# A change to a kernel

A Trainium2 kernel in raw Bass. Each change is traced through the code before it is run; then its result is given, and at the end why.

## The inputs

From the reference program:

~~~python
kernel_name = 'mk_decoder_preln_d1_seqx_r4_ae3bd0'
~~~

The reference program's inputs, by name, type and shape:

~~~text
x: float32 [8, 256, 256]
ctx_1024: float32 [8, 77, 256]
mask_BxSxS2_bk1: bool [8, 256, 77]
L0_attn_W_q: float32 [256, 256]
L0_attn_W_k: float32 [256, 256]
L0_attn_W_v: float32 [256, 256]
L0_attn_W_o: float32 [256, 256]
L0_xattn_W_Q: float32 [256, 1024]
L0_xattn_W_K: float32 [256, 1024]
L0_xattn_W_V: float32 [256, 1024]
L0_xattn_W_O: float32 [1024, 256]
L0_ffn_W_fc: float32 [1024, 256]
L0_ffn_b_fc: float32 [1024]
L0_ffn_A_fc: float32 [16, 256]
L0_ffn_B_fc: float32 [1024, 16]
L0_ffn_W_proj: float32 [256, 1024]
L0_ffn_b_proj: float32 [256]
L0_ffn_A_proj: float32 [16, 1024]
L0_ffn_B_proj: float32 [256, 16]
~~~

## The kernel

This version passes the check below. Parts that the changes do not touch are left out, as marked.

~~~python
from contextlib import ExitStack
import numpy as np
import concourse.bass as bass
from concourse import mybir
P = 128
F32 = mybir.dt.float32
F32R = mybir.dt.float32r
BF16 = mybir.dt.bfloat16
U8 = mybir.dt.uint8
ALU = mybir.AluOpType
ACT = mybir.ActivationFunctionType
AX_X = mybir.AxisListType.X
# ... lines 13 to 18 left out
def decoder_layer(nc, x, ctxT, mask, wqT, wkT, wvT, woT, wQ, wK, wV, wO, wfcT, bfc, Afc, BfcT,
                  wpjT, bpj, Apj, BpjT, cos, sin, out):
    NB, T, D = x.shape
    QT = T // P
    KD = D // P
    H = 16
    DH = D // H
    HH = H // 2
    HI = DH // 2
# ... lines 28 to 36 left out
    STK = 3 * DH
    SX = STK + 2
    SCALE = float(DH) ** -0.5
    XSCALE = float(DX) ** -0.5
    with ExitStack() as ctx:
        def sb(name, shape, dt=F32):
            return ctx.enter_context(nc.sbuf_tensor(name, shape, dt))
        def sem(name):
            return ctx.enter_context(nc.semaphore(name))
        bank = ctx.enter_context(nc.psum_tensor("banks", [P, 8, 512], F32))
# ... lines 47 to 70 left out
        xaT = pair("xaT", [P, KD, T])
        rot = sb("rot", [P, 2, 2, T])
        rot_s = pair("rot_s", [P, 2, 2, T])
# ... lines 74 to 77 left out
        q_stack = sb("q_stack", [P, HH, T], F32R)
        k_stack = sb("k_stack", [P, HH, T], F32R)
# ... lines 80 to 103 left out
        c2 = pair("c2", [P, 2, T])
        LOAD = KD * XD
        work = sb("work", [P, max(2 * LOAD, 4 * T + 16 * S2 + 3 * QT * D)])
        o = 4 * T
        p2T = work[0:S2, 0:o].rearrange("p (h t) -> p h t", t=T)
        gl = work[:, 0:o].rearrange("p (r a t) -> p r a t", r=2, t=T)
# ... lines 110 to 114 left out
        NS = NB * S2
# ... lines 116 to 126 left out
        VR = len(v_stage)
        wmax = sb("wmax", [P, 2])
# ... lines 129 to 134 stand in the diff
        raw_ld = [sem(f"raw{r}_ld") for r in range(2)] + [sem(f"raw{r}_reld") for r in range(2)]
        w_hi, w_lo = sem("w_hi"), sem("w_lo")
        kx_ps, kx_hi, kx_lo, kx_st = sem("kx_ps"), sem("kx_hi"), sem("kx_lo"), sem("kx_st")
        vx_ps, vx_ok, vx_st = sem("vx_ps"), sem("vx_ok"), [sem(f"vx_st{r}") for r in range(VR)]
        lora_up_ld, lora_down_ld, lora_ps = sem("lora_up_ld"), sem("lora_down_ld"), sem("lora_ps")
        wmax_ok, wmax_all, wstep = sem("wmax_ok"), sem("wmax_all"), sem("wstep")
        waited_sp, waited_dve, waited_pool = sem("waited_sp"), sem("waited_dve"), sem("waited_pool")
        x_ld, xres_ld = sem("x_ld"), sem("xres_ld")
        lna_st, lna_mv, lna_rs, xn_a_ok = sem("lna_st"), sem("lna_mv"), sem("lna_rs"), sem("xn_a_ok")
# ... lines 144 to 150 stand in the diff
        u_ok, ut_ps, rca_ok, att_ok = sem("u_ok"), sem("ut_ps"), sem("rca_ok"), sem("att_ok")
        atT_ps, att_hi, att_lo = sem("atT_ps"), sem("att_hi"), sem("att_lo")
        lna_ve, lnb_ve = sem("lna_ve"), sem("lnb_ve")
        o_ps, x1_ok = sem("o_ps"), sem("x1_ok")
        lnb_st, lnb_mv, lnb_rs, xn_b_ok = sem("lnb_st"), sem("lnb_mv"), sem("lnb_rs"), sem("xn_b_ok")
        xbT_ps, xbT_hi, xbT_lo = sem("xbT_ps"), sem("xbT_hi"), sem("xbT_lo")
        mask_ld, mask_ok, k2_ld, v2_ld = sem("mask_ld"), sem("mask_ok"), sem("k2_ld"), sem("v2_ld")
        q2_ps, q2_hi, q2_lo = sem("q2_ps"), sem("q2_hi"), sem("q2_lo")
        s2_ps, mx2_ok, sub_ok, e2_ok = sem("s2_ps"), sem("mx2_ok"), sem("sub_ok"), sem("e2_ok")
        sm2_ok, rc2_ok, nrm_ok = sem("sm2_ok"), sem("rc2_ok"), sem("nrm_ok")
        t2_ps, p2T_ok, c2_ps, c2_hi, c2_lo = (sem(n) for n in ("t2_ps", "p2T_ok", "c2_ps", "c2_hi", "c2_lo"))
        o2_ps, x2_ok, x2b_ok = sem("o2_ps"), sem("x2_ok"), sem("x2b_ok")
        fc_ps, gl_ok, hid_hi, hid_lo = sem("fc_ps"), sem("gl_ok"), sem("hid_hi"), sem("hid_lo")
        y_ps, y_ok, y_st = sem("y_ps"), sem("y_ok"), sem("y_st")
        def shifted_banks(a, g):
            ring = (0,) if isinstance(a, int) and a == 0 else (0, 5)
            return len(ring), ring[g % len(ring)]
        def elements(first, step):
            def run(eng):
# ... lines 170 to 173 left out
                    step(i, i - 1, i + 1, i + 2)
                step(NB - 2, NB - 3, NB - 1, None)
# ... lines 176 to 182 stand in the diff
                    [v.rearrange("p k n -> p (k n)") for v in wk2],
                    [v[:, 0:KD * NS] for v in k2]] + [
# ... lines 185 to 190 left out
        def load_raw(eng, k, *views):
            if k >= 2:
                eng.wait_ge(w_lo, k - 1)
# ... lines 194 to 197 left out
        def rows(w):
            return w.rearrange("(k p) n -> p k n", p=P)
        @block.sync
        def _(sp):
            sp.dma_start(x_in[:], x[0].rearrange("(q p) d -> p q d", p=P)).then_inc(x_ld, 16)
            load_raw(sp, QKV_W, *[(tiles(QKV_W, 3 * D)[:, :, j * D:(j + 1) * D], rows(w))
                              for j, w in enumerate((wqT, wkT, wvT))])
            load_raw(sp, WK_W, (tiles(WK_W, XD), rows(wK)))
            sp.dma_start(cos_t[:], cos).then_inc(const_ld, 16)
            sp.dma_start(sin_t[:], sin).then_inc(const_ld, 16)
            sp.dma_start(bfc_t[:], bfc).then_inc(const_ld, 16)
            sp.dma_start(bpj_t[:], bpj.broadcast_to([P, D])).then_inc(const_ld, 16)
            def load_x(n):
# ... lines 211 to 231 stand in the diff
                    sp.wait_ge(k2_zero, 1)
                sp.wait_ge(mask_ok, b)
                sp.sem_inc(waited_sp, 1)
                sp.dma_start(mask_u8[:], mask[b].rearrange("(q p) s -> p q s", p=P)).then_inc(mask_ld, 16)
                sp.wait_ge(s2_ps, 4 * b)
                sp.sem_inc(waited_sp, 1)
                for piece in range(2):
                    for p in range(2):
                        dst = k2[piece][64 * p:64 * p + DX, 0:XM * PAIR].bitcast(F32)
                        sp.dma_start(
                            dst.rearrange("p (m a s) -> p m a s", a=2, s=S2)[:, :, p, :],
                            k2_dram[piece, 64 * p:64 * p + DX].rearrange("p m (b s) -> p m b s", s=S2)[:, :, b, :]
                        ).then_inc(k2_ld, 16)
            def context_values(b):
                if isinstance(b, int) and b == 0:
                    for r in range(VR):
                        sp.wait_ge(vx_st[r], V_STORES[r])
                    sp.wait_ge(lora_ps, 2)
                sp.wait_ge(c2_ps, 4 * b)
                sp.sem_inc(waited_sp, 1)
# ... lines 252 to 259 stand in the diff
                    sp.dma_start(x_res[:], x[a].rearrange("(q p) d -> p q d", p=P)).then_inc(xres_ld, 16)
# ... lines 261 to 274 stand in the diff
            pool.memset(ident[:], 0.0)
            pool.memset(causal_qk[:], 0.0).then_inc(const_ok, 1)
# ... lines 277 to 286 left out
            pool.memset(v_aug[:, :, :, DH:DH + 1], 1.0).then_inc(const_ok, 1)
            pool.memset(k_stack[:].bitcast(F32), 1.0).then_inc(const_ok, 1)
# ... lines 289 to 292 left out
            def start_b():
                def store_keys(c):
                    m, count = K_GROUPS[c]
                    pool.wait_ge(kx_lo, 2 * (m + count))
                    for piece in range(2):
                        pool.dma_start(k2_dram[piece, :, m:m + count, :],
                                       k_stage[c][piece][:, 0:count].bitcast(F32)).then_inc(kx_st, 16)
# ... lines 300 to 303 left out
                load_raw(pool, WO_W, (tiles(WO_W, D), rows(woT)))
                pool.dma_start(x2[0:R, 0, :], Afc).then_inc(lora_up_ld, 16)
                pool.dma_start(lora_b, BfcT).then_inc(lora_up_ld, 16)
                load_raw(pool, WO2_W, (tiles(WO2_W, D), rows(wO)))
                load_raw(pool, FC_W, (tiles(FC_W, F), rows(wfcT)))
# ... lines 309 to 321 left out
                pool.dma_start(v2[0:R, :], Apj).then_inc(lora_down_ld, 16)
                load_raw(pool, WQ_W, (tiles(WQ_W, XD), rows(wQ)))
# ... lines 324 to 335 stand in the diff
                pool.wait_ge(ve_ok, n + 1)
                pool.tensor_tensor(rs[:], rs[:], half_a[:], ALU.pow).then_inc(rs_ok, 1)
# ... lines 338 to 342 left out
            def causal(a, g):
                pool.wait_ge(p_ok, HH * a + g + 1)
                pool.sem_inc(waited_pool, 1)
# ... lines 346 to 356 left out
                last.then_inc(x2b_ok, 1)
            def first():
# ... lines 359 to 374 stand in the diff
                    causal(a, 0)
                    causal(a, 1)
# ... lines 377 to 381 left out
                if M:
                    inverse_deviation(rs_a, lna_ve, lna_rs, m)
                if A:
                    for g in range(4, HH):
                        causal(a, g)
                if B:
# ... lines 388 to 396 stand in the diff
                    pool.wait_ge(y_ok, b + 1)
                    pool.dma_start(out[b].rearrange("(q p) d -> p q d", p=P), y).then_inc(y_st, 16)
# ... lines 399 to 401 left out
        def _(pe):
# ... lines 403 to 408 left out
            def keys(m):
                if m == 0:
                    pe.wait_ge(w_lo, CTX_W + 1)
                for half in range(2):
# ... lines 413 to 415 left out
                    for k in range(KD):
                        mm = product(bank[:, 3 + n % 4, 0:HS], both(wk2, slice(None), k, slice(m * P, m * P + P)),
# ... lines 418 to 420 left out
            def values2(t):
                if t == 0:
                    pe.wait_ge(w_lo, WV_W + 1)
                    pe.wait_ge(kx_lo, 2 * XM)
                rows = min(P, NS - t * P)
                for half in range(2):
# ... lines 427 to 429 left out
                    for k in range(KD):
                        mm = product(bank[0:rows, 3 + n % 4, :], both(ctx_s, slice(None), k, slice(t * P, t * P + rows)),
# ... lines 432 to 434 left out
            def lora_up():
                pe.wait_ge(vx_ok, 2 * VT)
                pe.wait_ge(lora_up_ld, 16 * 2)
                for k in range(KD):
                    for half in range(2):
                        mm = pe.matmul(bank[:, 3 + 2 * k + half, :], x2[0:R, 0, k * P:(k + 1) * P],
                                       lora_b[:, half * 512:(half + 1) * 512], start=True, stop=True)
                mm.then_inc(lora_ps, 1)
            def lora_down():
                pe.wait_ge(lora_down_ld, 16 * 2)
                pe.wait_ge(wstep, 6)
                for m in range(FM):
                    mm = pe.matmul(bank[:, 3 + m // 2, (m % 2) * D:(m % 2 + 1) * D], v2[0:R, m * P:(m + 1) * P],
                                   x2[0:R, 1, :], start=True, stop=True)
# ... lines 449 to 466 stand in the diff
                                     both(wqkv, slice(None), k, slice(w * D + j * P, w * D + (j + 1) * P)),
                                     both(xaT, slice(None), k), k == 0, k == KD - 1)
                mm.then_inc(qk_ps, 1)
            def project_v(a):
                pe.wait_ge(trig, 2 * a + 1)
                for q in range(QT):
                    for k in range(KD):
# ... lines 474 to 483 stand in the diff
                    pe.wait_ge(v_ok, a + 1)
                    pe.wait_ge(s_max, H * a + 1)
                else:
                    pe.wait_ge(s_max, H * a + 2 * g - 1)
                banks = ((2 * g) % 3, (2 * g + 1) % 3)
                for bk in banks:
                    pe.matmul(bank[:, bk, P:3 * P], ident_bf[:], causal_qk[:].rearrange("p a n -> p (a n)"),
                              start=True, stop=False, skip_group_check=True)
                for q in (1, 0):
                    for p in range(2):
                        rows = slice(64 * p, 64 * p + STK)
                        keys_q = (q + 1) * P
                        mm = pe.matmul(halves(banks[p])[:, 1 - q, 0:keys_q], q_stack[rows, g, q * P:(q + 1) * P],
                                       k_stack[rows, g, 0:keys_q], start=False, stop=(q == 0), skip_group_check=True)
                mm.then_inc(s_ps, 1)
            def transpose_max(a):
                pe.wait_ge(m_split, 3 * a + 3)
                for q in range(QT):
                    mm = pe.transpose(bank[0:32, 0, q * P:(q + 1) * P],
                                      mneg_s[:, 1 - q].rearrange("p a c h -> p (a c h)").bitcast(F32), ident[:])
                mm.then_inc(mT_ps, 1)
            def shifted(a, g):
                if g == 0:
                    pe.wait_ge(shift_ld, 16 * 2 * (a + 1))
                ring, bk = shifted_banks(a, g)
                if g >= ring:
                    pe.wait_ge(p_ok, HH * a + g + 1 - ring)
                for k in (1, 0):
                    for p in range(2):
                        rows = slice(64 * p, 64 * p + SX)
                        mm = pe.matmul(halves(bk + p)[:, 1 - k, k * P:T], k_stack[rows, g, k * P:(k + 1) * P],
                                       q_stack[rows, g, k * P:T], start=(k == 1), stop=(k == 0), skip_group_check=True)
                mm.then_inc(st_ps, 1)
            def weigh(a, g):
                pe.wait_ge(causal_ok, HH * a + 2 * g + 2)
                if g == 0:
                    pe.wait_ge(v_ok, a + 1)
                if g == 2:
                    pe.wait_ge(u_ok, 2 * a + 1)
# ... lines 523 to 529 left out
                mm.then_inc(pv_ps, 1)
            def turn_a(a):
                pe.wait_ge(u_ok, 2 * a + 2)
# ... lines 533 to 535 left out
                mm.then_inc(ut_ps, 1)
            def turn_back_a(a):
                pe.wait_ge(att_ok, a + 1)
# ... lines 539 to 551 left out
            def transpose_b(b, n):
                pe.wait_ge(xn_b_ok, 2 * b + n + 1)
                for k in range(KD):
                    for q in range(QT):
                        mm = pe.transpose(bank[:, 7 * n, k * T + q * P:k * T + (q + 1) * P],
                                          xn_b[:, q, k * P:(k + 1) * P], ident[:])
                mm.then_inc(xbT_ps, 1)
            def queries(b, g):
                if g == 0:
                    pe.wait_ge(xbT_hi, 2 * b + 1)
                    pe.wait_ge(xbT_lo, 2 * b + 1)
                    pe.wait_ge(gl_ok, 4 * b)
                for c in range(2):
                    m = 2 * g + c
                    for k in range(KD):
                        mm = product(halves(3 + g)[:, c, :], both(wq2, slice(None), k, slice(m * P, (m + 1) * P)),
                                     both(xbT, slice(None), k), k == 0, k == KD - 1)
                mm.then_inc(q2_ps, 1)
# ... lines 570 to 621 left out
            def hidden(b, g):
                if g == 0:
                    pe.wait_ge(xbT_hi, 2 * b + 2)
                    pe.wait_ge(xbT_lo, 2 * b + 2)
                    pe.wait_ge(c2_lo, 4 * b + 4)
                for c in range(2):
                    m = 2 * g + c
                    for k in range(KD):
                        mm = product(halves(3 + g)[:, c, :], both(wfc, slice(None), k, slice(m * P, (m + 1) * P)),
                                     both(xbT, slice(None), k), k == 0, k == KD - 1)
                mm.then_inc(fc_ps, 1)
            def project_down(b, g):
                pe.wait_ge(hid_lo, 4 * b + g + 1)
                for c in range(2):
                    m = 2 * g + c
                    for q in range(QT):
                        mm = product(halves(7)[:, q, :], both(hid, slice(None), m, slice(q * P, (q + 1) * P)),
                                     both(wpj, slice(None), m), m == 0 and q == 0, m == FM - 1,
                                     skip_group_check=True)
                if g == 3:
                    mm.then_inc(y_ps, 1)
            def first():
                pe.wait_ge(const_ok, 7)
                transpose_a(0)
                pe.wait_ge(w_lo, QKV_W + 1)
# ... lines 647 to 655 stand in the diff
                    queries(b, 3)
                if A and not B:
# ... lines 658 to 707 stand in the diff
                if A:
# ... lines 709 to 716 stand in the diff
                    output2(b, 3)
# ... lines 718 to 725 stand in the diff
                    transpose_b(b, 1)
                if A:
# ... lines 728 to 733 left out
                if B:
                    hidden(b, 0)
# ... lines 736 to 738 left out
                    weigh(a, 3)
                if B:
# ... lines 741 to 769 stand in the diff
            def split_hi(k):
                act.wait_ge(raw_sem[k], raw_count[k])
                if k == WQ_W:
                    act.wait_ge(vx_ps, 2 * VT)
                if k == WO2_W:
                    act.wait_ge(kx_st, 16 * 2 * len(K_GROUPS))
                if k == FC_W:
                    act.wait_ge(wstep, 6)
                if k == PJ_W:
                    act.wait_ge(wstep, 12)
                act.activation(split_to[k][0], raw_of[k], ACT.Copy).then_inc(w_hi, 1)
            def keys(m):
                for half in range(2):
                    n = 2 * m + half
                    act.wait_ge(kx_ps, n + 1)
                    act.activation(k_stage[m // KG][0][:, m % KG, half * HS:(half + 1) * HS], bank[:, 3 + n % 4, 0:HS],
                                   ACT.Copy).then_inc(kx_hi, 1)
# ... lines 787 to 793 stand in the diff
                    n = 2 * t + half
                    act.wait_ge(vx_ps, n + 1)
                    act.activation(v_stage[t % VR][0:rows, half * 512:(half + 1) * 512], bank[0:rows, 3 + n % 4, :],
                                   ACT.Copy).then_inc(vx_ok, 1)
            def copy(dst, src, done):
                act.activation(dst, src, ACT.Copy).then_inc(done, 1)
# ... lines 800 to 823 stand in the diff
                else:
                    act.wait_ge(pv_ps, 4 * a + g // 2 - 1)
                bk = shifted_banks(a, g)[1]
# ... lines 827 to 836 stand in the diff
            def attention_hi(a):
                act.wait_ge(atT_ps, a + 1)
                copy(attn_s[0].rearrange("p k t -> p (k t)"), bank[:, 0, :], att_hi)
            def xbT_part(b, n):
                act.wait_ge(xbT_ps, 2 * b + n + 1)
                act.wait_ge(fc_ps if n == 0 else q2_ps, 4 * b + 4 * n)
                copy(xbT[0][:].rearrange("p k t -> p (k t)"), bank[:, 7 * n, :], xbT_hi)
            def queries(b, g):
                act.wait_ge(q2_ps, 4 * b + g + 1)
                if g == 0:
                    act.wait_ge(y_ps, b)
                copy(q2[0][:, 2 * g:2 * g + 2], halves(3 + g), q2_hi)
# ... lines 849 to 851 left out
            def probabilities2(b, g):
# ... lines 853 to 857 left out
                copy(p2T.rearrange("p (c a) t -> p c (a t)", c=2), bank[0:S2, 5:7, :], p2T_ok)
            def context_hi(b, g):
                act.wait_ge(c2_ps, 4 * b + g + 1)
                act.wait_ge(o2_ps, 4 * b + g)
                copy(c2[0][:], halves(5), c2_hi)
            def hidden(b, g):
                act.wait_ge(fc_ps, 4 * b + g + 1)
                if g == 0:
                    act.wait_ge(c2_ps, 4 * b + 4)
                    act.wait_ge(s2_ps, 4 * b + 4)
                if g >= 2:
                    act.wait_ge(hid_lo, 4 * b + g - 1)
                for c in range(2):
                    m = 2 * g + c
                    last = act.activation(gl[:, g % 2, c, :], halves(3 + g)[:, c, :], ACT.Gelu,
                                          bias=bfc_t[:, m:m + 1])
                last.then_inc(gl_ok, 1)
                act.wait_ge(gl_ok, 4 * b + g + 1)
                copy(hid[0][:, 2 * g:2 * g + 2], gl[:, g % 2], hid_hi)
            def first():
# ... lines 878 to 893 stand in the diff
                    probabilities2(b, 0)
# ... lines 895 to 901 left out
                if A and not B:
                    for pr in range(XM // 2):
                        keys(pr)
                    split_hi(WV_W)
                    split_hi(WO_W)
# ... lines 907 to 912 left out
                if A:
# ... lines 914 to 961 stand in the diff
            def split_lo(k):
                dve.wait_ge(w_hi, k + 1)
                dve.tensor_tensor(split_to[k][1], raw_of[k], split_to[k][0].bitcast(F32),
                                  ALU.subtract).then_inc(w_lo, 1)
# ... lines 966 to 989 left out
            def keys(m):
                for half in range(2):
# ... lines 992 to 994 left out
                    dve.tensor_tensor(lo, bank[:, 3 + n % 4, 0:HS], hi.bitcast(F32), ALU.subtract).then_inc(kx_lo, 1)
            def statistics(src, st, mv, rs, sems, ve_ok, n):
# ... lines 997 to 1001 left out
                dve.sem_inc(waited_dve, 1)
# ... lines 1003 to 1014 left out
            def low(dst, src, hi, done):
                dve.tensor_tensor(dst, src, hi.bitcast(F32), ALU.subtract).then_inc(done, 1)
# ... lines 1017 to 1021 left out
            def norm_a(a):
                dve.wait_ge(xaT_ps, a)
# ... lines 1024 to 1036 stand in the diff
                    last = dve.tensor_tensor(dst, halves(2 - w),
                                             table[:].rearrange("p t -> p () t").broadcast_to([P, 2, T]), ALU.mult)
                last.then_inc(trig, 1)
            def maxima(a, h):
                if h % 2 == 0:
                    dve.wait_ge(s_ps, HH * a + h // 2 + 1)
                if h == 0:
                    dve.wait_ge(m_split, 3 * a)
                dve.tensor_reduce(mneg[:, :, h % 2, h // 2], bank[:, h % 3, 0:3 * P].rearrange("p (c n) -> p c n", n=P),
                                  AX_X, ALU.max, negate=True).then_inc(s_max, 1)
            def split_max(a):
                dve.wait_ge(s_max, H * a + H)
# ... lines 1049 to 1053 left out
                low(mneg_s[:, :, :, 1, :], mneg[:, 1:3], mneg_s[:, :, :, 0, :], m_split)
            def attention(a):
                dve.wait_ge(ut_ps, a + 1)
                u = bank[:, 0:QT, :].rearrange("p q (h e) -> p q h e", h=H)
                dve.reciprocal(rc_a[:], u[:, :, :, DH]).then_inc(rca_ok, 1)
                dve.wait_ge(rca_ok, a + 1)
                for q in range(QT):
                    last = dve.tensor_tensor(attn[:, q, :].rearrange("p (h d) -> p h d", h=H), u[:, q, :, 0:DH],
                                             rc_a[:, q].rearrange("p h -> p h ()").broadcast_to([P, H, DH]), ALU.mult)
                last.then_inc(att_ok, 1)
# ... lines 1064 to 1085 left out
            def xbT_part(b, n):
                dve.wait_ge(xbT_hi, 2 * b + n + 1)
                low(xbT[1][:].rearrange("p k t -> p (k t)"), bank[:, 7 * n, :],
                    xbT[0][:].rearrange("p k t -> p (k t)"), xbT_lo)
            def queries(b, g):
                dve.wait_ge(q2_hi, 4 * b + g + 1)
                low(q2[1][:, 2 * g:2 * g + 2], halves(3 + g), q2[0][:, 2 * g:2 * g + 2], q2_lo)
# ... lines 1093 to 1111 left out
            def context_lo(b, g):
                dve.wait_ge(c2_hi, 4 * b + g + 1)
                low(c2[1][:], halves(5), c2[0][:], c2_lo)
# ... lines 1115 to 1118 left out
            def hidden_lo(b, g):
                dve.wait_ge(hid_hi, 4 * b + g + 1)
                low(hid[1][:, 2 * g:2 * g + 2], gl[:, g % 2], hid[0][:, 2 * g:2 * g + 2], hid_lo)
# ... lines 1122 to 1126 left out
            def first():
                statistics_a(0)
                norm_a(0)
                xaT_part(0)
                split_lo(QKV_W)
# ... lines 1132 to 1143 stand in the diff
                    softmax2(b, 0)
                if A and not B:
                    for pr in range(XM // 2):
                        keys(pr)
                    split_lo(WV_W)
                    split_lo(WO_W)
# ... lines 1150 to 1155 left out
                if B:
                    sums2(b, 0)
                    queries(b, 3)
# ... lines 1159 to 1200 left out
                if A:
                    maxima(a, 15)
# ... lines 1203 to 1210 stand in the diff
                    norm_b(b, 1)
                    xbT_part(b, 1)
                if A and not B:
                    add_lora(0, FC_W)
                    split_lo(WO2_W)
                    split_lo(FC_W)
                if M:
                    statistics_a(m)
                    norm_a(m)
                if A and not B:
                    split_lo(WQ_W)
                    largest(1, PJ_W)
                    scale(1, PJ_W)
# ... lines 1224 to 1251 stand in the diff
IN_ORDER = ["x", "ctxT", "mask", "wqT", "wkT", "wvT", "woT", "wQ", "wK", "wV", "wO", "wfcT", "bfc", "Afc", "BfcT",
            "wpjT", "bpj", "Apj", "BpjT", "cos", "sin"]
def rotary_tables(tokens, head_width, repeat):
# ... lines 1255 to 1261 stand in the diff
           L0_ffn_W_proj, L0_ffn_b_proj, L0_ffn_A_proj, L0_ffn_B_proj):
    import concourse.bacc as bacc
    from concourse.bass_utils import run_bass_kernel_spmd
    H = 16
    nb, tokens, d = x.shape
# ... lines 1267 to 1274 stand in the diff
        "mask": np.asarray(mask_BxSxS2_bk1),
        "wqT": rotary_order(L0_attn_W_q), "wkT": rotary_order(L0_attn_W_k),
        "wvT": np.asarray(L0_attn_W_v).T, "woT": np.asarray(L0_attn_W_o).T,
        "wQ": L0_xattn_W_Q, "wK": L0_xattn_W_K, "wV": L0_xattn_W_V, "wO": L0_xattn_W_O,
        "wfcT": np.asarray(L0_ffn_W_fc).T, "bfc": np.asarray(L0_ffn_b_fc).reshape(f // P, P).T,
        "Afc": L0_ffn_A_fc, "BfcT": np.asarray(L0_ffn_B_fc).T,
        "wpjT": np.asarray(L0_ffn_W_proj).T, "bpj": np.asarray(L0_ffn_b_proj).reshape(1, d),
        "Apj": L0_ffn_A_proj, "BpjT": np.asarray(L0_ffn_B_proj).T, "cos": cos, "sin": sin,
# ... lines 1283 to 1285 left out
    for name in IN_ORDER:
        a = np.ascontiguousarray(laid[name])
        arrays[f"in_{name}"] = a
        args.append(nc.dram_tensor(f"in_{name}", a.shape, mybir.dt.from_np(a.dtype), kind="ExternalInput").ap())
    out = nc.dram_tensor("out_y", x.shape, F32, kind="ExternalOutput").ap()
# ... lines 1291 to 1293 left out
~~~

## The check

Each version is built for the chip and then run in the instruction-level simulator with its race detector on. The run must end, and the outputs must be finite and agree with the reference within bounds. A version can fail by a data race, a semaphore race, a deadlock, NaN or inf, wrong values, a read of memory that it has not written, or a refusal by the build. The simulator fills memory that was never written with NaN and refuses most reads of bytes that still belong to an earlier tile. The race detector takes semaphore waits and drains, with what follows from them, as order. Queue order serves between TensorE's matmuls and transposes, except in the row-tile case below; on another engine it does not order a compute instruction's write after an earlier compute instruction's read, whatever the distance. It also counts as data races, when nothing orders them, two engines on one PSUM bank and 32-partition quadrant, reads included; two matmuls from different row tiles of one tiling mode into one bank and quadrant; and two Pool instructions in which different Q7 cores both read or both write the same 16 partitions, the cores being counted from each operand's start partition. A wait on an engine's compute instruction covers its earlier compute instructions. Most reads of SBUF or PSUM bytes last written under another tensor's name are refused, padding included.

## Change 1, to the kernel above

~~~diff
--- before.py
+++ after.py
@@ -129,6 +129,7 @@
         wscale = sb("wscale", [P, 2])
         winv = sb("winv", [P, 2])
         k2_dram = nc.dram_tensor("k2_dram", [2, P, XM, NS], F32, kind="Internal").ap()
+        rot_dram = nc.dram_tensor("rot_dram", [2, 2, 2, P, T], F32, kind="Internal").ap()
         v2_dram = nc.dram_tensor("v2_dram", [NS, XD], F32, kind="Internal").ap()
         block = ctx.enter_context(nc.Block())
         const_ld, const_ok, k2_zero = sem("const_ld"), sem("const_ok"), sem("k2_zero")
@@ -144,7 +145,7 @@
         xaT_ps, xaT_hi, xaT_lo = sem("xaT_ps"), sem("xaT_hi"), sem("xaT_lo")
         qk_ps, v_ps, v_ok = sem("qk_ps"), sem("v_ps"), sem("v_ok")
         trig, rot_ok, rot_hi, rot_lo = sem("trig"), sem("rot_ok"), sem("rot_hi"), sem("rot_lo")
-        stack_ld, shift_ld = sem("stack_ld"), sem("shift_ld")
+        rot_st, stack_ld, shift_ld = sem("rot_st"), sem("stack_ld"), sem("shift_ld")
         s_ps, s_max = sem("s_ps"), sem("s_max")
         m_split, mT_ps, mT_ok = sem("m_split"), sem("mT_ps"), sem("mT_ok")
         st_ps, p_ok, pv_ps, causal_ok = sem("st_ps"), sem("p_ok"), sem("pv_ps"), sem("causal_ok")
@@ -176,7 +177,7 @@
                 step(NB - 1, NB - 2, None, None)
                 step(None, NB - 1, None, None)
             return run
-        N_CONST = 5
+        STACK_DMAS = 8
         QKV_W, WK_W, CTX_W, WV_W, WO_W, WO2_W, FC_W, WQ_W, PJ_W = range(9)
         K_GROUPS = [(g, min(KG, XM - g)) for g in range(0, XM, KG)]
         split_to = [[v[:].rearrange("p k n -> p (k n)") for v in wqkv],
@@ -211,21 +212,27 @@
                 sp.wait_ge(xn_a_ok, n)
                 sp.sem_inc(waited_sp, 1)
                 sp.dma_start(x_in[:], x[n].rearrange("(q p) d -> p q d", p=P)).then_inc(x_ld, 16)
-            def stacks(n):
-                for w, (stack, order) in enumerate(((q_stack, (0, 0, 1)), (k_stack, (0, 1, 0)))):
-                    if w == 0:
-                        sp.wait_ge(st_ps, HH * n)
+            def store_rotated(n):
+                sp.wait_ge(stack_ld, 16 * STACK_DMAS * n)
+                sp.sem_inc(waited_sp, 1)
+                for w in range(2):
                     for piece, done in ((0, rot_hi), (1, rot_lo)):
                         sp.wait_ge(done, 2 * n + w + 1)
-                        for c in range(3):
-                            if order[c] != piece:
-                                continue
-                            for p in range(2):
-                                for j in range(2):
-                                    row = 64 * p + c * DH + j * HI
-                                    sp.dma_start(stack[row:row + HI, :, :].bitcast(F32),
-                                                 rot_s[piece][64 * p:64 * p + 64, w, j, :].bitcast(F32)
-                                                 ).then_inc(stack_ld, 16)
+                        sp.sem_inc(waited_sp, 1)
+                        sp.dma_start(rot_dram[w, piece].rearrange("j x t -> x j t"),
+                                     rot_s[piece][:, w].bitcast(F32)).then_inc(rot_st, 16)
+            def stacks(n):
+                sp.wait_ge(rot_st, 16 * 4 * (n + 1))
+                sp.sem_inc(waited_sp, 1)
+                sp.wait_ge(st_ps, HH * n)
+                sp.sem_inc(waited_sp, 1)
+                for w, (stack, pieces, one) in enumerate(((q_stack, 0, 2 * DH), (k_stack, DH, 0))):
+                    rows = rot_dram[w].rearrange("c j (i g p) t -> p (c j i) g t", g=HH, p=2)
+                    for p in range(2):
+                        at = 64 * p + pieces
+                        sp.dma_start(stack[at:at + 2 * DH, :, :].bitcast(F32), rows[p]).then_inc(stack_ld, 16)
+                        at = 64 * p + one
+                        sp.dma_start(stack[at:at + DH, :, :].bitcast(F32), rows[p, 0:DH]).then_inc(stack_ld, 16)
             def context(b):
                 if isinstance(b, int) and b == 0:
                     sp.wait_ge(kx_st, 16 * 2 * len(K_GROUPS))
@@ -252,8 +259,12 @@
                 sp.dma_start(v2, v2_dram.rearrange("(b s) n -> b s n", s=S2)[b]).then_inc(v2_ld, 16)
             def first():
                 load_x(1)
+                store_rotated(0)
                 stacks(0)
+                store_rotated(1)
             def step(a, b, n, m):
+                if n is not None and b is not None:
+                    store_rotated(n)
                 if a is not None:
                     sp.wait_ge(x1_ok, a)
                     sp.sem_inc(waited_sp, 1)
@@ -261,14 +272,14 @@
                     if m is not None:
                         load_x(m)
                     sp.wait_ge(mT_ok, a + 1)
+                    sp.sem_inc(waited_sp, 1)
                     for p in range(2):
                         sp.dma_start(q_stack[64 * p + STK:64 * p + SX, :, :].bitcast(F32),
                                      mnegT[p * H:(p + 1) * H, :].bitcast(F32)).then_inc(shift_ld, 16)
                     context(a)
+                    context_values(a)
                 if n is not None:
                     stacks(n)
-                if a is not None:
-                    context_values(a)
             elements(first, step)(sp)
         @block.gpsimd
         def _(pool):
@@ -324,12 +335,14 @@
                 load_raw(pool, PJ_W, (tiles(PJ_W, D), rows(wpjT)))
             def rotate(a, w):
                 pool.wait_ge(trig, 2 * a + w + 1)
-                if w == 0:
-                    pool.wait_ge(ut_ps, a)
+                if w == 0 and not (isinstance(a, int) and a < 2):
+                    pool.wait_ge(ut_ps, a - 1)
                 pool.tensor_tensor(rot[:, w, 0, :], tcos[:, 0, :], tsin[:, 1, :], ALU.subtract)
                 pool.tensor_tensor(rot[:, w, 1, :], tcos[:, 1, :], tsin[:, 0, :], ALU.add).then_inc(rot_ok, 1)
                 pool.wait_ge(rot_hi, 2 * a + w + 1)
                 pool.wait_ge(rot_ok, 2 * a + w + 1)
+                if w == 0 and not (isinstance(a, int) and a == 0):
+                    pool.wait_ge(rot_st, 16 * 4 * a)
                 pool.tensor_tensor(rot_s[1][:, w], rot[:, w], rot_s[0][:, w].bitcast(F32),
                                    ALU.subtract).then_inc(rot_lo, 1)
             def inverse_deviation(rs, ve_ok, rs_ok, n):
@@ -359,16 +372,19 @@
                 inverse_deviation(rs_a, lna_ve, lna_rs, 0)
                 load_raw(pool, CTX_W, (tiles(CTX_W, NS), rows(ctxT)))
                 load_raw(pool, WV_W, (tiles(WV_W, XD), rows(wV)))
-                rotate(0, 0)
-                rotate(0, 1)
                 inverse_deviation(rs_a, lna_ve, lna_rs, 1)
+                for n in range(2):
+                    rotate(n, 0)
+                    rotate(n, 1)
                 start_b()
             def step(a, b, n, m):
                 A, B, N, M = (e is not None for e in (a, b, n, m))
+                if B and N:
+                    rotate(n, 0)
+                    rotate(n, 1)
                 if B:
                     normalise(b, 0)
                     normalise(b, 1)
-                if B:
                     normalise(b, 2)
                     normalise(b, 3)
                 if A:
@@ -388,9 +404,6 @@
                     residual_bias(b)
                 if A and not B:
                     quantiser(1)
-                if N:
-                    rotate(n, 0)
-                    rotate(n, 1)
                 if A:
                     inverse_deviation(rs_b, lnb_ve, lnb_rs, 2 * a)
                 if B:
@@ -449,18 +462,19 @@
                 mm.then_inc(lora_ps, 1)
             def transpose_a(a):
                 pe.wait_ge(xn_a_ok, a + 1)
+                if isinstance(a, int) and a == 1:
+                    pe.wait_ge(trig, 2)
                 for k in range(KD):
                     for q in range(QT):
-                        mm = pe.transpose(bank[:, 2, k * T + q * P:k * T + (q + 1) * P],
+                        mm = pe.transpose(bank[:, 1, k * T + q * P:k * T + (q + 1) * P],
                                           xn_a[:, q, k * P:(k + 1) * P], ident[:])
                 mm.then_inc(xaT_ps, 1)
             def project(a, w):
                 if w == 0:
                     pe.wait_ge(xaT_hi, a + 1)
                     pe.wait_ge(xaT_lo, a + 1)
-                    pe.wait_ge(u_ok, 2 * a)
-                else:
-                    pe.wait_ge(att_ok, a)
+                    if not (isinstance(a, int) and a == 0):
+                        pe.wait_ge(v_ok, a)
                 for j in range(2):
                     for k in range(KD):
                         mm = product(halves(2 - w)[:, j, :],
@@ -474,10 +488,10 @@
                         mm = product(halves(2)[:, q, :], both(xaT, slice(None), k, slice(q * P, (q + 1) * P)),
                                      both(wqkv, slice(None), k, slice(2 * D, 3 * D)), k == 0, k == KD - 1)
                 mm.then_inc(v_ps, 1)
-            def scores(a, g):
+            def scores(a, g, rotated):
                 if g == 0:
-                    pe.wait_ge(stack_ld, 16 * 24 * (a + 1))
-                    pe.wait_ge(trig, 2 * a + 2)
+                    pe.wait_ge(stack_ld, 16 * STACK_DMAS * (a + 1))
+                    pe.wait_ge(trig, 2 * rotated)
                     if not (isinstance(a, int) and a == 0):
                         pe.wait_ge(xbT_lo, 2 * a - 1)
                 elif g == 1:
@@ -647,9 +661,19 @@
                 project(0, 0)
                 project(0, 1)
                 project_v(0)
+                transpose_a(1)
+                project(1, 0)
+                project(1, 1)
             def step(a, b, n, m):
                 A, B, N, M = (e is not None for e in (a, b, n, m))
-                if B:
+                if A:
+                    rotated = n + 1 if N else a + 1
+                if B:
+                    if N:
+                        project(n, 0)
+                    transpose_b(b, 0)
+                    if N:
+                        project(n, 1)
                     for g in range(3):
                         queries(b, g)
                     scores2(b, 0)
@@ -658,50 +682,50 @@
                     for pr in range(XM):
                         keys(pr)
                 if A:
-                    scores(a, 0)
+                    scores(a, 0, rotated)
                 if B:
                     scores2(b, 1)
                 if A:
-                    scores(a, 1)
+                    scores(a, 1, rotated)
                 if A and not B:
                     values2(0)
                 if B:
                     transpose2(b, 0)
                 if A:
-                    scores(a, 2)
+                    scores(a, 2, rotated)
                 if A and not B:
                     values2(1)
                 if B:
                     weigh2(b, 0)
                     scores2(b, 2)
                 if A:
-                    scores(a, 3)
+                    scores(a, 3, rotated)
                 if A and not B:
                     values2(2)
                 if B:
                     transpose2(b, 1)
                     output2(b, 0)
                 if A:
-                    scores(a, 4)
+                    scores(a, 4, rotated)
                 if B:
                     weigh2(b, 1)
                     scores2(b, 3)
                 if A:
-                    scores(a, 5)
+                    scores(a, 5, rotated)
                 if A and not B:
                     values2(3)
                 if B:
                     transpose2(b, 2)
                     output2(b, 1)
                 if A:
-                    scores(a, 6)
+                    scores(a, 6, rotated)
                 if B:
                     weigh2(b, 2)
                 if A and not B:
                     for v in range(4, VT):
                         values2(v)
                 if A:
-                    scores(a, 7)
+                    scores(a, 7, rotated)
                 if B:
                     transpose2(b, 3)
                     output2(b, 2)
@@ -709,8 +733,6 @@
                     transpose_max(a)
                 if B:
                     weigh2(b, 3)
-                if N:
-                    transpose_a(n)
                 if A and not B:
                     lora_up()
                 if B:
@@ -718,8 +740,6 @@
                 if A:
                     for g in range(3):
                         shifted(a, g)
-                    if N:
-                        pe.wait_ge(xaT_lo, n + 1)
                     weigh(a, 0)
                     shifted(a, 3)
                 if B:
@@ -741,29 +761,23 @@
                     hidden(b, 1)
                 if A:
                     turn_a(a)
-                if N:
-                    project(n, 0)
+                if B:
+                    hidden(b, 2)
                 if A:
                     turn_back_a(a)
-                if N:
-                    project(n, 1)
-                if B:
-                    hidden(b, 2)
+                if B:
                     hidden(b, 3)
                 if A:
                     output_a(a)
                 if N:
                     project_v(n)
-                if B:
-                    project_down(b, 0)
-                    project_down(b, 1)
-                if A:
-                    if not B:
-                        pe.wait_ge(w_lo, PJ_W + 1)
-                    transpose_b(a, 0)
-                if B:
-                    project_down(b, 2)
-                    project_down(b, 3)
+                if M:
+                    transpose_a(m)
+                if B:
+                    for g in range(4):
+                        project_down(b, g)
+                if A and not B:
+                    pe.wait_ge(w_lo, PJ_W + 1)
             elements(first, step)(pe)
         @block.scalar
         def _(act):
@@ -787,7 +801,7 @@
             def values2(t):
                 rows = min(P, NS - t * P)
                 if t == 1:
-                    act.wait_ge(rot_lo, 2)
+                    act.wait_ge(rot_lo, 4)
                 if t >= VR:
                     act.wait_ge(vx_st[t % VR], 16 * (t // VR))
                 for half in range(2):
@@ -800,24 +814,26 @@
             def xaT_part(a):
                 act.wait_ge(xaT_ps, a + 1)
                 act.wait_ge(v_ps, a)
-                copy(xaT[0][:].rearrange("p k t -> p (k t)"), bank[:, 2, :], xaT_hi)
+                copy(xaT[0][:].rearrange("p k t -> p (k t)"), bank[:, 1, :], xaT_hi)
             def values(a):
                 act.wait_ge(v_ps, a + 1)
                 act.wait_ge(pv_ps, 4 * a)
                 copy(v_aug[:, :, :, 0:DH], halves(2).rearrange("p q (h d) -> p q h d", h=H), v_ok)
             def rotated(a, w):
                 act.wait_ge(rot_ok, 2 * a + w + 1)
+                if w == 0 and not (isinstance(a, int) and a == 0):
+                    act.wait_ge(rot_st, 16 * 4 * a)
                 copy(rot_s[0][:, w], rot[:, w], rot_hi)
             def maxima(a):
                 act.wait_ge(mT_ps, a + 1)
                 act.wait_ge(shift_ld, 32 * a)
                 copy(mnegT[:], bank[0:32, 0, 0:T], mT_ok)
-            def exponentials(a, g):
+            def exponentials(a, g, rotated):
                 act.wait_ge(st_ps, HH * a + g + 1)
                 if g < 4:
                     if g == 0:
                         act.wait_ge(pv_ps, 4 * a)
-                        act.wait_ge(rot_ok, 2 * a + 2)
+                        act.wait_ge(rot_ok, 2 * rotated)
                         if isinstance(a, int) and a == 0:
                             for r in range(2, VR):
                                 act.wait_ge(vx_st[r], V_STORES[r])
@@ -827,10 +843,10 @@
                 n = 2 * g % 8
                 act.activation(probs[:, n:n + 2, :], bank[:, bk:bk + 2, P:4 * P], ACT.Exp,
                                scale=SCALE).then_inc(p_ok, 1)
-            def unnormalised(a, c):
+            def unnormalised(a, c, rotated):
                 act.wait_ge(pv_ps, 4 * a + 2 * c + 2)
                 if c == 0:
-                    act.wait_ge(rot_lo, 2 * a + 2)
+                    act.wait_ge(rot_lo, 2 * rotated)
                     if isinstance(a, int) and a == 0:
                         act.wait_ge(vx_st[1], V_STORES[1])
                 copy(unnorm[:, 2 * c:2 * c + 2], halves(2), u_ok)
@@ -878,16 +894,27 @@
                 xaT_part(0)
                 split_hi(QKV_W)
                 split_hi(WK_W)
-                split_hi(CTX_W)
                 rotated(0, 0)
                 rotated(0, 1)
                 values(0)
+                xaT_part(1)
+                split_hi(CTX_W)
+                rotated(1, 0)
+                rotated(1, 1)
                 act.wait_ge(const_ld, 16 * 4)
             def step(a, b, n, m):
                 A, B, N, M = (e is not None for e in (a, b, n, m))
-                if B:
-                    for g in range(3):
-                        queries(b, g)
+                if A:
+                    turned = n + 1 if N else a + 1
+                if B:
+                    xbT_part(b, 0)
+                    queries(b, 0)
+                    if N:
+                        rotated(n, 0)
+                    queries(b, 1)
+                    queries(b, 2)
+                    if N:
+                        rotated(n, 1)
                     exponentials2(b, 0)
                     queries(b, 3)
                     exponentials2(b, 1)
@@ -914,48 +941,41 @@
                     maxima(a)
                 if B:
                     context_hi(b, 3)
-                if N:
-                    xaT_part(n)
                 if A and not B:
                     split_hi(WO2_W)
                 if A:
                     for g in range(2):
-                        exponentials(a, g)
+                        exponentials(a, g, turned)
                 if A and not B:
                     split_hi(FC_W)
                 if A:
                     for g in range(2, 4):
-                        exponentials(a, g)
+                        exponentials(a, g, turned)
                 if A and not B:
                     split_hi(WQ_W)
                 if B:
                     xbT_part(b, 1)
                 if A:
                     for g in range(4, 6):
-                        exponentials(a, g)
-                    unnormalised(a, 0)
+                        exponentials(a, g, turned)
+                    unnormalised(a, 0, turned)
                     for g in range(6, 8):
-                        exponentials(a, g)
-                    unnormalised(a, 1)
+                        exponentials(a, g, turned)
+                    unnormalised(a, 1, turned)
                 if A and not B:
                     split_hi(PJ_W)
                 if B:
                     hidden(b, 0)
+                    hidden(b, 1)
                 if A:
                     attention_hi(a)
-                if N:
-                    rotated(n, 0)
-                if B:
-                    hidden(b, 1)
-                if N:
-                    rotated(n, 1)
                 if B:
                     hidden(b, 2)
                     hidden(b, 3)
                 if N:
                     values(n)
-                if A:
-                    xbT_part(a, 0)
+                if M:
+                    xaT_part(m)
             elements(first, step)(act)
         @block.vector
         def _(dve):
@@ -1024,13 +1044,17 @@
                 norm(x_in, xn_a, mv_a, rs_a, sems_a, a)
             def xaT_part(a):
                 dve.wait_ge(xaT_hi, a + 1)
-                low(xaT[1][:].rearrange("p k t -> p (k t)"), bank[:, 2, :],
+                low(xaT[1][:].rearrange("p k t -> p (k t)"), bank[:, 1, :],
                     xaT[0][:].rearrange("p k t -> p (k t)"), xaT_lo)
             def rotary(a, w):
                 dve.wait_ge(qk_ps, 2 * a + w + 1)
                 if w == 0:
-                    dve.wait_ge(pv_ps, 4 * a)
-                    dve.wait_ge(const_ld, 16 * 4)
+                    if isinstance(a, int) and a == 0:
+                        dve.wait_ge(const_ld, 16 * 4)
+                    else:
+                        dve.wait_ge(rot_ok, 2 * a)
+                    if not (isinstance(a, int) and a < 2):
+                        dve.wait_ge(pv_ps, 4 * (a - 1))
                 else:
                     dve.wait_ge(rot_ok, 2 * a + w)
                 for dst, table in ((tcos, cos_t), (tsin, sin_t)):
@@ -1132,12 +1156,20 @@
                 split_lo(WK_W)
                 rotary(0, 0)
                 rotary(0, 1)
-                split_lo(CTX_W)
                 statistics_a(1)
                 norm_a(1)
+                xaT_part(1)
+                split_lo(CTX_W)
+                rotary(1, 0)
+                rotary(1, 1)
             def step(a, b, n, m):
                 A, B, N, M = (e is not None for e in (a, b, n, m))
                 if B:
+                    if N:
+                        rotary(n, 0)
+                    xbT_part(b, 0)
+                    if N:
+                        rotary(n, 1)
                     mask_bias(b)
                     for g in range(3):
                         queries(b, g)
@@ -1203,8 +1235,6 @@
                     split_max(a)
                 if B:
                     context_lo(b, 3)
-                if N:
-                    xaT_part(n)
                 if B:
                     residual_b(b)
                     statistics_b(b, 1)
@@ -1224,28 +1254,26 @@
                     for part in range(3):
                         quantise(1, PJ_W, part)
                     add_lora(1, PJ_W)
+                if B:
+                    hidden_lo(b, 0)
                 if A:
                     attention(a)
-                if N:
-                    rotary(n, 0)
+                if B:
+                    hidden_lo(b, 1)
                 if A:
                     attention_lo(a)
+                if B:
+                    hidden_lo(b, 2)
                 if A and not B:
                     split_lo(PJ_W)
-                if N:
-                    rotary(n, 1)
-                if B:
-                    hidden_lo(b, 0)
-                    hidden_lo(b, 1)
                 if A:
                     residual_a(a)
                     statistics_b(a, 0)
                     norm_b(a, 0)
                 if B:
-                    hidden_lo(b, 2)
                     hidden_lo(b, 3)
-                if A:
-                    xbT_part(a, 0)
+                if M:
+                    xaT_part(m)
                 if B:
                     result(b)
             elements(first, step)(dve)
@@ -1255,7 +1283,7 @@
     half = head_width // 2
     theta = np.float32(10000.0) ** (np.float32(-2.0) * np.arange(half, dtype=np.float32) / np.float32(head_width))
     angles = np.arange(tokens, dtype=np.float32)[None, :] * theta.astype(np.float32)[:, None]
-    rows = [np.tile(np.repeat(f(angles).astype(np.float32), repeat, axis=0), (2, 1)) for f in (np.cos, np.sin)]
+    rows = [np.repeat(f(angles).astype(np.float32), repeat, axis=0) for f in (np.cos, np.sin)]
     return rows
 def kernel(x, ctx_1024, mask_BxSxS2_bk1, L0_attn_W_q, L0_attn_W_k, L0_attn_W_v, L0_attn_W_o, L0_xattn_W_Q,
            L0_xattn_W_K, L0_xattn_W_V, L0_xattn_W_O, L0_ffn_W_fc, L0_ffn_b_fc, L0_ffn_A_fc, L0_ffn_B_fc,
@@ -1267,8 +1295,8 @@
     hw = d // H
     def rotary_order(w):
         w = np.asarray(w).reshape(H // 2, 2, hw // 2, 2, d)
-        return w.transpose(4, 3, 1, 2, 0).reshape(d, d)
-    cos, sin = rotary_tables(tokens, hw, H // 2)
+        return w.transpose(4, 3, 2, 0, 1).reshape(d, d)
+    cos, sin = rotary_tables(tokens, hw, H)
     f = L0_ffn_W_fc.shape[0]
     laid = {
         "x": x, "ctxT": np.asarray(ctx_1024).transpose(2, 0, 1).reshape(d, -1),
~~~

### Trace

1. Hunks in diff order.
- A DRAM tensor `rot_dram` [2,2,2,P,T] and a semaphore `rot_st` are added. `N_CONST` gives way to `STACK_DMAS = 8`.
- SP: `store_rotated` is new, `stacks` is rewritten to read `rot_dram`, and `first` and `step` are reordered.
- Pool: `rotate` waits for `ut_ps, a - 1` and for `rot_st`. In `first`, `inverse_deviation(..., 1)` now comes before both pairs of rotates. In `step`, the rotates move to the front.
- PE: `transpose_a` uses bank 1, `project` has new waits, and `scores` takes `rotated`. `first` also projects element 1. The step order changes.
- ACT and DVE: `xaT_part` reads bank 1, waits count with `rotated`, and both `first` and `step` are reordered.
- Host: `rotary_order` and the tables have a new row order.

2. Layout of `rot_dram`. SX = 3*DH + 2 must fit in 64 rows; with H = 16 and two k tiles filling one 512-column bank at T = 256, D = 256, DH = 16, HI = 8. The host order is `transpose(4, 3, 2, 0, 1)`, so the row inside half j is x = 16i + 2g + p. The view `"c j (i g p) t -> p (c j i) g t"` has strides 256T for c, 128T for j and 16T for i. With i counting 8, these merge into one dim of 32. `rows[p]` is [32, 8, T] and the target `stack[at:at + 2 * DH]` is [32, 8, T].

3. Order of the pieces. q rows hold hi, lo, then hi at 2*DH. k rows hold hi at 0, then hi, lo from DH. The products are hi·hi, lo·hi and hi·lo, as before with (0,0,1) and (0,1,0). The DMA count is 2 stacks × 2 p × 2 = 8, equal to `STACK_DMAS`. The tables repeat each of 8 angles 16 times, giving 128 rows, which matches x. The values agree.

4. DRAM write and read of `rot_dram`. Each `store_rotated` adds 4·16 = 64. `stacks(n)` waits for 64(n+1), and `store_rotated(n)` waits for `stack_ld` 128n. Is each reuse ordered? `store_rotated(1)` waits for 128 before it writes, so the element-0 reads have landed. The full increment is what the Trainium skill's DMA page requires before dependent bytes are touched.

5. `rot_s` reuse. `rotated(1, 0)` and `rotate(1, 0)` wait for `rot_st` 64, which covers all four stores of element 0. The w = 1 writes follow those waits on the same engines. The store for element 1 cannot begin until `stack_ld` reaches 128, after `rot_st` reached 64, so no later increment can fill that count.

6. `rot` reuse on Pool. `rotate(1, 0)` rewrites `rot[:, 0]`, which Pool read for `rot_lo` 1. It waits for `trig` 3; DVE `rotary(1, 0)` waits for `rot_ok` 2, whose instruction lies behind that read in Pool's queue. `rotate(1, 1)` waits for `trig` 4, behind `rot_ok` 3. Both are covered.

7. PSUM banks. `transpose_a(1)` writes bank 1 after `trig` 2, when rotary(0,1) has read it. `project(1, 0)` writes bank 2 after `v_ok` 1. `project(1, 1)` writes bank 1 after `xaT_hi` and `xaT_lo` 2, waited at w = 0. `scores(0, 0)` waits for `trig` 4. In a middle trip a = 1, n = 2, `project(2, 0)` waits for `v_ok` 2 and `xaT_lo` 3. What `output_a` writes is left out, so its bank is not judged.

8. Prologue on Pool and DVE, run by hand, since the order of `inverse_deviation` moved. Pool `first`:
- `inverse_deviation(rs_a, lna_ve, lna_rs, 0)` waits for `lna_ve` 1.
- The CTX_W and WV_W loads follow.
- `inverse_deviation(rs_a, lna_ve, lna_rs, 1)` runs `pool.wait_ge(ve_ok, n + 1)`, so `lna_ve` ≥ 2.
- Only then come `rotate(0, 0)`, `rotate(0, 1)`, `rotate(1, 0)` and `rotate(1, 1)`.

DVE `first`: `statistics_a(0)`, `norm_a(0)`, `xaT_part(0)`, the QKV and WK splits, `rotary(0, 0)`, `rotary(0, 1)`, and after them `statistics_a(1)`.

9. Can DVE reach `statistics_a(1)`? `rotary(0, 0)` takes the a == 0 branch and waits only for `qk_ps` 1 and `const_ld` 64, so `trig` becomes 1. `rotary(0, 1)` takes `else: dve.wait_ge(rot_ok, 2 * a + w)`, which is `rot_ok` ≥ 1. The only increment of `rot_ok` printed is at the end of the second `tensor_tensor` in Pool's `rotate`. The first such call stands behind Pool's wait for `lna_ve` 2.

10. Can `lna_ve` reach 2 otherwise? Its increments belong to `statistics(src, st, mv, rs, sems, ve_ok, n)` on DVE. The increment line itself is left out, but `ve_ok` ≥ n + 1 for element n says one per element, and the second comes from `statistics_a(1)`. That call is behind `rotary(0, 1)` in DVE's stream. Pool waits for DVE and DVE waits for Pool: a closed cycle with `lna_ve` = 1 and `rot_ok` = 0.

11. Does the former order support this reading? It had the rotates of element 0 before `inverse_deviation(..., 1)`, so Pool raised `rot_ok` to 1 as soon as `trig` was 1 and DVE could go on. The move removed that. The other engines stop too: ACT waits at `rotated(0, 0)` for `rot_ok` 1, never reaches `values(0)`, and SP waits for `rot_hi` 1. PE `project_v(0)` needs `trig` 1 and runs, then `transpose_a(1)` waits for `xn_a_ok` 2 for ever.

12. Remaining places. The ring of `tcos`/`tsin` reuse: `rotary(2, 0)` waits for `rot_ok` 4 and `pv_ps` 4, and `exponentials(1, 0, 3)` waits for `rot_ok` 6. `unnormalised(1, 0, 3)` waits for `rot_lo` 6 and `rotate(2, 0)` for `ut_ps` 1. Those counts agree. Which buffers alias is left out.

13. Weighing. Nothing before the stall shows a race, an unwritten read or an illegal operand. The cycle of steps 8 to 10 lies in the prologue, has no data-dependent part and is met on every schedule, before any output is stored. The forecast is a hang: Pool at `lna_ve` ≥ 2, DVE at `rot_ok` ≥ 1.

Verdict before the run: it deadlocks (chance of passing: 4 in 100).

### Result

The version deadlocked.

~~~text
DeadlockException: Deadlock detected!
simulate(): machine quiescent with 14 timeline(s) still parked — deadlock:
  Core 0: PL waits for DVE, DVE waits for PL.
  The program has branches, so an instruction said to be still to come may never run.
  Core 0: PL is stuck at I-385 (TensorTensor, kernel.py:350): lna_ve (Sem163) is 1 and must be >= 2. DVE I-4757 (TensorScalarPtr, kernel.py:1027) would add 1, but comes 7 instructions after I-4747, where DVE is stuck; 3 more instructions would add to it.
  Core 0: DVE is stuck at I-4747 (TensorTensor, kernel.py:1061): rot_ok (Sem141) is 
~~~

## Trying a fix

Steps 8 to 10 found it: Pool (PL) holds at `lna_ve` 1, needing 2; DVE's increment at I-4757 lies behind I-4747, stuck on `rot_ok`, where the message is cut. Pool's `first` must rotate element 0 before `inverse_deviation(..., 1)`; element 1's rotates may follow it.

~~~diff
--- before.py
+++ after.py
@@ -373,8 +373,9 @@
                 load_raw(pool, CTX_W, (tiles(CTX_W, NS), rows(ctxT)))
                 load_raw(pool, WV_W, (tiles(WV_W, XD), rows(wV)))
+                rotate(0, 0)
+                rotate(0, 1)
                 inverse_deviation(rs_a, lna_ve, lna_rs, 1)
-                for n in range(2):
-                    rotate(n, 0)
-                    rotate(n, 1)
+                rotate(1, 0)
+                rotate(1, 1)
                 start_b()
             def step(a, b, n, m):
~~~

Pool now raises `rot_ok` to 2 before it needs `lna_ve` 2, so DVE passes `rotary(0, 1)` and reaches `statistics_a(1)`. Element 1's rotates still follow `norm_a(1)` and `xaT_part(1)`, as DVE's stream does. No count or space changes. The remaining risk is a second fault after the prologue: bank 1 beside `output_a`, or buffers that alias in left-out lines. The printed waits agree, so a pass is likelier than not. Chance of passing: 77 in 100.

The patched version passed the check.

The run confirms that the prologue no longer deadlocks and that the version passes in the simulator; the patched version was not run on a chip. The patch cures the fault: it restores Pool's earlier order for element 0 and adds no wait. It gives up the early `inverse_deviation(..., 1)` and the loop over both elements. The "must" of the try is too strong. DVE's stuck wait needs only `rot_ok` 1, so `rotate(0, 0)` alone ahead of `inverse_deviation(..., 1)` would open this cycle, and so would `statistics_a(1)` ahead of `rotary(0, 1)` on DVE. Neither was run. The other hunks passed only together, so none is proven alone.

## Why change 1 failed

The deciding rule is that each engine runs its stream in order, so an increment that stands behind a wait cannot happen until that wait is met. Before the change Pool's rotates of element 0 stood ahead of its wait for the second `lna_ve`, which kept the two streams apart. A chip would hang too (not run); the Trainium skill's page on debugging hangs names unsatisfiable semaphore waits as a cause.

The trace in hindsight. The forecast was right, and for the real cause. Steps 8 to 10 decided it, and they hold. Step 1 is wrong on a side point: no DVE wait counts with `rotated`; the waits that do are in ACT and in PE's `scores`. Step 10 inferred the `lna_ve` increment inside `statistics` from a body that is left out; the message confirms that it is on DVE behind the stuck instruction, but its line, 1027, is among those left out. Step 2 tied T = 256 and D = 256 to how the tiles fill a bank; the printed shape of `x`, [8, 256, 256], gives them directly. Step 7 left the bank of `output_a` open and step 12 left aliasing open. The deadlock itself settles neither, but the patched version, which differs only in Pool's prologue order, passed the check with the same PE code and buffers.

To carry over. When calls are reordered or grouped into a loop in one engine's stream, list each wait beside the increments newly behind it, and check that the increment which the wait needs can be reached without one of those.
